# A change to a kernel

A Trainium2 kernel in raw Bass. Each change is traced through the code before it is run; then its result is given, and at the end why.

## The inputs

From the reference program:

~~~python
kernel_name = 'mk_dlrm_tower_d1_rec_r8_5dce54'
~~~

The reference program's inputs, by name, type and shape:

~~~text
dense_ctx: float32 [2048, 16]
ids: int32 [2048, 32]
tbl_0: float32 [1250, 256]
tbl_1: float32 [1000, 256]
tbl_2: float32 [1000, 256]
tbl_3: float32 [1000, 256]
tbl_4: float32 [12500, 256]
tbl_5: float32 [1250, 256]
tbl_6: float32 [1250, 256]
tbl_7: float32 [1000, 256]
tbl_8: float32 [12500, 256]
tbl_9: float32 [1000, 256]
tbl_10: float32 [1250, 256]
tbl_11: float32 [1000, 256]
tbl_12: float32 [12500, 256]
tbl_13: float32 [1000, 256]
tbl_14: float32 [1000, 256]
tbl_15: float32 [1000, 256]
tbl_16: float32 [12500, 256]
tbl_17: float32 [12500, 256]
tbl_18: float32 [1250, 256]
tbl_19: float32 [1000, 256]
tbl_20: float32 [1000, 256]
tbl_21: float32 [1000, 256]
tbl_22: float32 [12500, 256]
tbl_23: float32 [1250, 256]
tbl_24: float32 [1250, 256]
tbl_25: float32 [1000, 256]
tbl_26: float32 [1000, 256]
tbl_27: float32 [12500, 256]
tbl_28: float32 [1000, 256]
tbl_29: float32 [12500, 256]
tbl_30: float32 [1000, 256]
tbl_31: float32 [1000, 256]
W_top1: float32 [512, 512]
b_top1: float32 [512]
W_top2: float32 [512, 256]
b_top2: float32 [256]
W_top3: float32 [256, 1]
~~~

## The kernel

This version passes the check below. Lines that stand in the diff are not repeated here, as marked.

~~~python
import concourse.bass as bass
from concourse import mybir
# ... lines 3 to 8 stand in the diff
B = 2048
N = 32
D = 256
C = 16
H1 = 512
# ... lines 14 to 40 stand in the diff
            return stack.enter_context(nc.sbuf_tensor(name, shape, dt))
        def ps(name):
# ... lines 43 to 335 stand in the diff
        "b2": np.ascontiguousarray(np.asarray(b_top2).reshape(K2, P).T),
        "w3": np.ascontiguousarray(np.asarray(W_top3).reshape(K2, P).T),
    }
    nc = bacc.Bacc("TRN2", target_bir_lowering=False, num_devices=1)
    args = [nc.dram_tensor(n, a.shape, mybir.dt.from_np(a.dtype), kind="ExternalInput").ap()
            for n, a in arrays.items()]
    y = nc.dram_tensor("y", (1, B), F32, kind="ExternalOutput").ap()
    dlrm_tower(nc, *args, y)
    result = run_bass_kernel_spmd(nc, [arrays], core_ids=[0])
    return result.results[0]["y"].reshape(B, 1)
~~~

## The check

Each version is built for the chip and then run in the instruction-level simulator with its race detector on. The run must end, and the outputs must be finite and agree with the reference within bounds. A version can fail by a data race, a semaphore race, a deadlock, NaN or inf, wrong values, a read of memory that it has not written, or a refusal by the build. The simulator fills memory that was never written with NaN and refuses most reads of bytes that still belong to an earlier tile. The race detector takes semaphore waits and drains, with what follows from them, as order. Queue order serves between TensorE's matmuls and transposes, except in the row-tile case below; on another engine it does not order a compute instruction's write after an earlier compute instruction's read, whatever the distance. It also counts as data races, when nothing orders them, two engines on one PSUM bank and 32-partition quadrant, reads included; two matmuls from different row tiles of one tiling mode into one bank and quadrant; and two Pool instructions in which different Q7 cores both read or both write the same 16 partitions, the cores being counted from each operand's start partition. A wait on an engine's compute instruction covers its earlier compute instructions. Most reads of SBUF or PSUM bytes last written under another tensor's name are refused, padding included.

## Change 1, to the kernel above

~~~diff
--- before.py
+++ after.py
@@ -3,6 +3,8 @@
 from concourse.alu_op_type import AluOpType as ALU
 from contextlib import ExitStack
 F32 = mybir.dt.float32
+F32R = mybir.dt.float32r
+I32 = mybir.dt.int32
 U32 = mybir.dt.uint32
 ACT = mybir.ActivationFunctionType
 P = 128
@@ -14,27 +16,45 @@
 H2 = 256
 PAIRS = N * (N - 1) // 2
 FEAT = PAIRS + C
-SPT = P // N
-TPQ = 4
-TILES = B // SPT
-QUADS = TILES // TPQ
-GROUP = 512
-GROUPS = B // GROUP
-QPG = QUADS // GROUPS
-TPG = TILES // GROUPS
-RING = 8
-ROUNDS = QUADS // RING
-RPG = QPG // RING
-HALF = RPG // 2
+PAIR_AT = [r * (2 * N - r - 1) // 2 for r in range(N)]
 KD = D // P
 KF = FEAT // P
 K1 = H1 // P
 K2 = H2 // P
-PAIR_AT = [r * (2 * N - r - 1) // 2 for r in range(N)]
-T1_BANKS = N // TPQ
+NM = 2
+NG = N - NM
+VM = 1000
+KV = -(-VM // P)
+V_LAST = VM - (KV - 1) * P
+STEP = 64
+FPG = P // STEP
+TILES = NG // FPG
+STEPS = B // STEP
+BANKS = 4
+BANK = [4, 4, 4, TILES - 12]
+BLOCKS = STEP * N // P
+BPQ = 4
+SPB = P // N
+GROUP = 512
+GROUPS = B // GROUP
+SPG = GROUP // STEP
+BPG = GROUP // SPB
+UPG = SPG * BANKS
+PPG = 2 * NM
+HOTS = KV // 2
+WHOLE, EARLY, LATE = (0, BPG), (0, 96), (96, 32)
 A0 = {"t1": 0, "t2": 4, "l1": 6, "l2": 8, "l3": 9, "all": 10}
 A1 = {"t1": 0, "t2": 4, "l1": 6, "l2": 8, "all": 9}
-def dlrm_tower(nc, table, ids, base, ident, ctx_rows, w1, b1, w2, b2, w3, y):
+BETWEEN = -1
+DENSE_PLAN = ([("t1", n, BETWEEN) for n in range(8)] + [("t2", k, 1 + k) for k in range(4)]
+              + [("l1", m, u) for m, u in enumerate((7, 9, 13, 15))]
+              + [("l2", 0, 18), ("l2", 1, 20), ("l3", 0, 22)])
+EARLY_PLAN = ([("t1", n, 24 + n // 3) for n in range(8)] + [("t2", k, 27 + k // 2) for k in range(4)]
+              + [("l1", m, u) for m, u in enumerate((29, 29, 30, 30))]
+              + [("l2", 0, 31), ("l2", 1, 31), ("l3", 0, 31)])
+SELECT_PLAN = [("hot", p * HOTS + c, 6 * p + c) for p in range(PPG) for c in range(HOTS)] + \
+              [("sel", p, 6 * p + HOTS + 1) for p in range(PPG)]
+def dlrm_tower(nc, table, ids, base, ident, tab_m, ids_m, chunk_row, ctx_rows, w1, b1, w2, b2, w3, y):
     stack = ExitStack()
     with stack:
         def sb(name, shape, dt=F32):
@@ -43,293 +63,419 @@
             return stack.enter_context(nc.psum_tensor(name, [P, 512], F32))
         def sem(name):
             return stack.enter_context(nc.semaphore(name))
-        ids_sb = sb("ids_sb", [P, TILES], mybir.dt.int32)
-        base_sb = sb("base_sb", [P, 1])
+        ids_sb = sb("ids_sb", [P, STEPS * TILES], I32)
+        base_sb = sb("base_sb", [P, TILES])
         ident_sb = sb("ident_sb", [P, P])
-        ctx_sb = sb("ctx_sb", [P, GROUPS, SPT, C])
+        chunk_row_sb = sb("chunk_row_sb", [P, KV])
+        ids_m_sb = sb("ids_m_sb", [P, NM, B], I32)
+        ctx_sb = sb("ctx_sb", [P, GROUPS, SPB, C])
         w1_sb = sb("w1_sb", [P, KF, H1])
         b1_sb = sb("b1_sb", [P, K1])
         w2_sb = sb("w2_sb", [P, K1, H2])
         b2_sb = sb("b2_sb", [P, K2])
         w3_sb = sb("w3_sb", [P, K2])
-        row_at = sb("row_at", [P, RING * TPQ], U32)
-        rows = sb("rows", [P, RING, TPQ, D])
-        rows_t = sb("rows_t", [P, 2, KD, TPQ * P])
-        gram = sb("gram", [P, N, TPG])
-        feat = sb("feat", [P, SPT, FEAT])
+        row_at = sb("row_at", [P, 2, TILES], U32)
+        rows = sb("rows", [P, 2, TILES, D])
+        rows_t = sb("rows_t", [P, 2, KD, STEP * N])
+        tab_hi = sb("tab_hi", [P, NM, KV, D], F32R)
+        tab_lo = sb("tab_lo", [P, NM, KV, D], F32R)
+        hot = sb("hot", [P, HOTS, GROUP], F32R)
+        sel_t = sb("sel_t", [P, GROUPS, KD, NM, GROUP])
+        gram = sb("gram", [P, N, BPG])
+        tab_raw = gram[:, :, :].rearrange("p a b -> p (a b)").rearrange(
+            "p (f c d) -> p f c d", f=NM, c=KV)
+        feat = sb("feat", [P, SPB, FEAT])
+        h1 = feat
         feat_t = sb("feat_t", [P, KF, GROUP])
-        h1 = sb("h1", [P, K1, GROUP])
-        h2 = sb("h2", [P, K2, GROUP])
+        h2 = feat_t
         y_sb = sb("y_sb", [1, B])
-        turn_ps = [[ps(f"turn_ps{i}{k}") for k in range(KD)] for i in range(2)]
+        turn_ps = [ps(f"turn_ps{k}") for k in range(KD)]
         gram_ps = [ps(f"gram_ps{i}") for i in range(2)]
         dense_ps = [ps(f"dense_ps{i}") for i in range(2)]
-        ids_in = sem("ids_in")
-        ident_in = sem("ident_in")
-        consts_in = sem("consts_in")
+        sel_ps = [ps(f"sel_ps{k}") for k in range(KD)]
+        ids_in, ids_rest_in, ident_in = sem("ids_in"), sem("ids_rest_in"), sem("ident_in")
+        tab_in = [sem(f"tab_in{f}") for f in range(NM)]
+        ids_m_in, consts_in = sem("ids_m_in"), sem("consts_in")
         staged = sem("staged")
         slots_taken = sem("slots_taken")
-        landed = [sem(f"landed{s}") for s in range(RING)]
-        turned = sem("turned")
-        rows_t_dve = sem("rows_t_dve")
-        rows_t_act = sem("rows_t_act")
+        landed = [sem(f"landed{i}") for i in range(2 * BANKS)]
+        turned = [sem(f"turned{k}") for k in range(KD)]
+        kept = [sem(f"kept{k}") for k in range(KD)]
         gram_done = sem("gram_done")
         gram_kept = sem("gram_kept")
-        full0, full1 = sem("full0"), sem("full1")
-        done0, done1 = sem("done0"), sem("done1")
+        split_hi, split_lo = sem("split_hi"), sem("split_lo")
+        hot_done = sem("hot_done")
+        sel_done = sem("sel_done")
+        sel_kept = sem("sel_kept")
+        full = [sem(f"full{i}") for i in range(2)]
+        done = [sem(f"done{i}") for i in range(2)]
+        act_went_on = sem("act_went_on")
         stored = sem("stored")
+        first_of = [A0, A1]
+        def bank_view(c):
+            f0 = sum(BANK[:c]) * FPG
+            return slice(f0, f0 + BANK[c] * FPG)
         block = stack.enter_context(nc.Block())
         @block.sync
         def _(sp):
-            sp.dma_start(ids_sb[:, :], ids).then_inc(ids_in, 16)
+            early = 2 * TILES
+            sp.dma_start(ids_sb[:, 0:early], ids[:, 0:early]).then_inc(ids_in, 16)
             sp.dma_start(base_sb[:, :], base).then_inc(ids_in, 16)
             sp.dma_start(ident_sb[:, :], ident).then_inc(ident_in, 16)
+            for f in range(NM):
+                sp.dma_start(tab_raw[:, f, 0:KV - 1, :],
+                             tab_m[f, 0:(KV - 1) * P, :].rearrange("(c p) d -> p c d", p=P)
+                             ).then_inc(tab_in[f], 16)
+                sp.dma_start(tab_raw[0:V_LAST, f, KV - 1, :], tab_m[f, (KV - 1) * P:VM, :]
+                             ).then_inc(tab_in[f], 16)
+                if f == 0:
+                    sp.dma_start(chunk_row_sb[:, :], chunk_row).then_inc(ids_m_in, 16)
+                    sp.dma_start(ids_m_sb[:, :, 0:GROUP], ids_m[:, 0:GROUP].partition_broadcast(P)
+                                 ).then_inc(ids_m_in, 16)
+            sp.dma_start(ids_sb[:, early:], ids[:, early:]).then_inc(ids_rest_in, 16)
+            sp.dma_start(ids_m_sb[:, :, GROUP:], ids_m[:, GROUP:].partition_broadcast(P)
+                         ).then_inc(consts_in, 16)
             sp.dma_start(ctx_sb[:, :, :, :],
-                         ctx_rows.rearrange("(g t) (s c) -> t g s c", t=TPG, c=C)).then_inc(consts_in, 16)
+                         ctx_rows.rearrange("(g t) (s c) -> t g s c", t=BPG, c=C)).then_inc(consts_in, 16)
             sp.dma_start(w1_sb[:, :, :], w1.rearrange("(k p) n -> p k n", p=P)).then_inc(consts_in, 16)
             sp.dma_start(w2_sb[:, :, :], w2.rearrange("(k p) n -> p k n", p=P)).then_inc(consts_in, 16)
             sp.dma_start(b1_sb[:, :], b1).then_inc(consts_in, 16)
             sp.dma_start(b2_sb[:, :], b2).then_inc(consts_in, 16)
             sp.dma_start(w3_sb[:, :], w3).then_inc(consts_in, 16)
-            sp.wait_ge(done0, A0["all"] * GROUPS)
+            sp.wait_ge(done[0], A0["all"] * (GROUPS + 1))
             sp.dma_start(y, y_sb[:, :]).then_inc(stored, 16)
             sp.wait_ge(stored, 16)
         @block.gpsimd
         def _(pool):
-            with pool.Fori(0, ROUNDS) as r:
-                for s in range(RING):
-                    pool.wait_ge(staged, r * RING + (s + 1))
-                    pool.sem_inc(slots_taken, 1)
-                    for t in range(TPQ):
-                        at = s * TPQ + t
-                        nc.gpsimd.indirect_dma_start(
-                            out=rows[:, s, t, :], out_offset=None, in_=table,
-                            in_offset=bass.IndirectOffsetOnAxis(ap=row_at[:, at:at + 1], axis=0),
-                        ).then_inc(landed[s], 16)
+            with pool.Fori(0, STEPS // 2) as r:
+                for par in range(2):
+                    for c in range(BANKS):
+                        pool.wait_ge(staged, r * (2 * BANKS) + (par * BANKS + c + 1))
+                        pool.sem_inc(slots_taken, 1)
+                        for t in range(4 * c, 4 * c + BANK[c]):
+                            nc.gpsimd.indirect_dma_start(
+                                out=rows[:, par, t, :], out_offset=None, in_=table,
+                                in_offset=bass.IndirectOffsetOnAxis(ap=row_at[:, par, t:t + 1], axis=0),
+                            ).then_inc(landed[par * BANKS + c], 16)
         @block.tensor
         def _(pe):
-            def turn(s, rnd, q):
-                pe.wait_ge(landed[s], rnd * (16 * TPQ) + 16 * TPQ)
+            def turn(par, c, rnd, n):
+                pe.wait_ge(landed[par * BANKS + c], rnd * (16 * BANK[c]) + 16 * BANK[c])
+                for k in range(KD):
+                    if not isinstance(n, int) or n > 0:
+                        pe.wait_ge(kept[k], n)
+                    for t in range(BANK[c]):
+                        last = nc.tensor.transpose(turn_ps[k][:, t * P:(t + 1) * P],
+                                                   rows[:, par, 4 * c + t, k * P:(k + 1) * P],
+                                                   ident_sb[:, :])
+                    last.then_inc(turned[k], 1)
+            def multiply(par, c, q):
+                if c == 0:
+                    for k in range(KD):
+                        pe.wait_ge(kept[k], q + BANKS)
                 if not isinstance(q, int) or q >= 2:
-                    pe.wait_ge(rows_t_dve, q - 1)
-                    pe.wait_ge(rows_t_act, q - 1)
-                for k in range(KD):
-                    for t in range(TPQ):
-                        last = nc.tensor.transpose(turn_ps[s % 2][k][:, t * P:(t + 1) * P],
-                                                   rows[:, s, t, k * P:(k + 1) * P], ident_sb[:, :])
-                last.then_inc(turned, 1)
-            def gram_of(s, q, first=False):
-                pe.wait_ge(rows_t_dve, q + 1)
-                pe.wait_ge(rows_t_act, q + 1)
-                if not first:
                     pe.wait_ge(gram_kept, q - 1)
-                for t in range(TPQ):
+                for b in range(BPQ):
                     for k in range(KD):
-                        x = rows_t[:, s % 2, k, t * P:(t + 1) * P]
-                        last = nc.tensor.matmul(gram_ps[s % 2][:, t * P:(t + 1) * P], x, x,
+                        at = (c * BPQ + b) * P
+                        x = rows_t[:, par, k, at:at + P]
+                        last = nc.tensor.matmul(gram_ps[c % 2][:, b * P:(b + 1) * P], x, x,
                                                 start=(k == 0), stop=(k == KD - 1))
                 last.then_inc(gram_done, 1)
-            def pair(s, rnd, first=False):
-                q = rnd * RING + s
-                if s + 1 < RING:
-                    turn(s + 1, rnd, q + 1)
+            def select(piece, g):
+                f, half = divmod(piece, 2)
+                pe.wait_ge(hot_done, g * (PPG * HOTS) + (piece + 1) * HOTS)
+                if isinstance(g, int) and g == 0 and half == 0:
+                    pe.wait_ge(split_lo, 2 * f + 2)
+                if half == 0 and (f or not isinstance(g, int) or g):
+                    pe.wait_ge(sel_kept, g * NM + f)
+                for k in range(KD):
+                    for c in range(HOTS):
+                        v = half * HOTS + c
+                        rows_v = V_LAST if v == KV - 1 else P
+                        for tab in (tab_hi, tab_lo):
+                            last = nc.tensor.matmul(
+                                sel_ps[k][:, :], tab[0:rows_v, f, v, k * P:(k + 1) * P],
+                                hot[0:rows_v, c, :], start=(v == 0 and tab is tab_hi),
+                                stop=(v == KV - 1 and tab is tab_lo))
+                last.then_inc(sel_done, 1)
+            def dense(kind, n, d, part):
+                i = n % 2
+                end = part[0] + part[1]
+                cols = SPB * part[1]
+                if kind == "t1":
+                    if n == 0:
+                        pe.wait_ge(gram_kept, quads_of(d, part))
+                    if n > 1 or not isinstance(d, int) or d > 0:
+                        pe.wait_ge(done[i], d * first_of[i]["all"] + n // 2)
+                    for c in range(4):
+                        j = n * 4 + c
+                        if j < N - 1:
+                            last = nc.tensor.transpose(dense_ps[i][0:end, c * P:(c + 1) * P],
+                                                       gram[:, j, 0:end], ident_sb[:, :])
+                elif kind == "t2":
+                    for b in range(2):
+                        pe.wait_ge(done[b], d * first_of[b]["all"] + (first_of[b]["t2"] + n // 2))
+                    for c in range(SPB):
+                        last = nc.tensor.transpose(dense_ps[i][:, c * P:c * P + end],
+                                                   feat[0:end, c, n * P:(n + 1) * P],
+                                                   ident_sb[0:end, 0:end])
+                elif kind == "l1":
+                    for b in range(2):
+                        pe.wait_ge(done[b], d * first_of[b]["all"] + (first_of[b]["l1"] + n // 2))
+                    for k in range(KF):
+                        last = nc.tensor.matmul(dense_ps[i][:, 0:cols], w1_sb[:, k, n * P:(n + 1) * P],
+                                                feat_t[:, k, 0:cols], start=(k == 0), stop=(k == KF - 1))
+                elif kind == "l2":
+                    for b in range(2):
+                        pe.wait_ge(done[b], d * first_of[b]["all"] + first_of[b]["l2"])
+                    for k in range(K1):
+                        last = nc.tensor.matmul(dense_ps[i][:, 0:cols], w2_sb[:, k, n * P:(n + 1) * P],
+                                                h1[:, k, 0:cols], start=(k == 0), stop=(k == K1 - 1))
                 else:
-                    turn(0, rnd + 1, q + 1)
-                gram_of(s, q, first)
-            def rounds(g, start, end):
-                with pe.Fori(start, end) as i:
-                    for s in range(RING):
-                        pair(s, g * RPG + i)
-            def dense_front(g):
-                pe.wait_ge(gram_kept, g * QPG + QPG)
-                for n in range(T1_BANKS):
-                    if n % 2 == 0 and (n or not isinstance(g, int) or g):
-                        pe.wait_ge(done0, g * A0["all"] + (A0["t1"] + n // 2))
-                    if n % 2 == 1 and (n > 1 or not isinstance(g, int) or g):
-                        pe.wait_ge(done1, g * A1["all"] + (A1["t1"] + n // 2))
-                    for c in range(TPQ):
-                        j = n * TPQ + c
-                        if j < N - 1:
-                            last = nc.tensor.transpose(dense_ps[n % 2][:, c * P:(c + 1) * P],
-                                                       gram[:, j, :], ident_sb[:, :])
-                    last.then_inc((full0, full1)[n % 2], 1)
-                for k in range(KF):
-                    pe.wait_ge(done0, g * A0["all"] + (A0["t2"] + k // 2))
-                    pe.wait_ge(done1, g * A1["all"] + (A1["t2"] + k // 2))
-                    for c in range(SPT):
-                        last = nc.tensor.transpose(dense_ps[k % 2][:, c * P:(c + 1) * P],
-                                                   feat[:, c, k * P:(k + 1) * P], ident_sb[:, :])
-                    last.then_inc((full0, full1)[k % 2], 1)
-            def dense_back(g):
-                for m in range(K1):
-                    pe.wait_ge(done0, g * A0["all"] + (A0["l1"] + m // 2))
-                    pe.wait_ge(done1, g * A1["all"] + (A1["l1"] + m // 2))
-                    for k in range(KF):
-                        last = nc.tensor.matmul(dense_ps[m % 2][:, :], w1_sb[:, k, m * P:(m + 1) * P],
-                                                feat_t[:, k, :], start=(k == 0), stop=(k == KF - 1))
-                    last.then_inc((full0, full1)[m % 2], 1)
-                pe.wait_ge(done0, g * A0["all"] + A0["l2"])
-                pe.wait_ge(done1, g * A1["all"] + A1["l2"])
-                for m in range(K2):
-                    for k in range(K1):
-                        last = nc.tensor.matmul(dense_ps[m % 2][:, :], w2_sb[:, k, m * P:(m + 1) * P],
-                                                h1[:, k, :], start=(k == 0), stop=(k == K1 - 1))
-                    last.then_inc((full0, full1)[m % 2], 1)
-                pe.wait_ge(done0, g * A0["all"] + A0["l3"])
-                pe.wait_ge(done1, g * A1["all"] + A1["all"])
-                for k in range(K2):
-                    last = nc.tensor.matmul(dense_ps[0][0:1, :], w3_sb[:, k:k + 1], h2[:, k, :],
-                                            start=(k == 0), stop=(k == K2 - 1))
-                last.then_inc(full0, 1)
+                    pe.wait_ge(done[0], d * A0["all"] + A0["l3"])
+                    pe.wait_ge(done[1], d * A1["all"] + A1["all"])
+                    for k in range(K2):
+                        last = nc.tensor.matmul(dense_ps[0][0:1, 0:cols], w3_sb[:, k:k + 1],
+                                                h2[:, k, 0:cols], start=(k == 0), stop=(k == K2 - 1))
+                last.then_inc(full[i], 1)
+            def group(g, plan):
+                for u in range(UPG):
+                    i, c = divmod(u, BANKS)
+                    if not (isinstance(g, int) and g == GROUPS - 1 and i == SPG - 1):
+                        turn((i + 1) % 2, c, g * (SPG // 2) + (i + 1) // 2, g * UPG + (u + BANKS))
+                    if u == 0:
+                        for kind, n, d, part in plan.get(BETWEEN, ()):
+                            dense(kind, n, d, part)
+                    multiply(i % 2, c, g * UPG + u)
+                    for kind, n, d, part in plan.get(u, ()):
+                        if kind == "sel":
+                            select(n, g + 1)
+                        elif kind != "hot":
+                            dense(kind, n, d, part)
             pe.wait_ge(ident_in, 16)
-            turn(0, 0, 0)
-            for s in range(RING):
-                pair(s, 0, first=(s < 2))
-            rounds(0, 1, RPG)
-            pe.wait_ge(consts_in, 16 * 6)
-            dense_front(0)
+            for p in range(PPG):
+                select(p, 0)
+            for c in range(BANKS):
+                turn(0, c, 0, c)
+            group(0, plan_of(0))
+            pe.wait_ge(consts_in, 16 * 7)
             with pe.Fori(1, GROUPS - 1) as g:
-                rounds(g, 0, HALF)
-                dense_back(g - 1)
-                rounds(g, HALF, RPG)
-                dense_front(g)
-            rounds(GROUPS - 1, 0, HALF)
-            dense_back(GROUPS - 2)
-            rounds(GROUPS - 1, HALF, RPG - 1)
-            for s in range(RING - 1):
-                pair(s, ROUNDS - 1)
-            gram_of(RING - 1, QUADS - 1)
-            dense_front(GROUPS - 1)
-            dense_back(GROUPS - 1)
+                group(g, plan_of(g))
+            group(GROUPS - 1, plan_of(GROUPS - 1))
+            for kind, n, _ in DENSE_PLAN:
+                dense(kind, n, GROUPS, LATE)
         @block.vector
         def _(dve):
-            def keep_turned(s, q):
-                dve.wait_ge(turned, q + 1)
-                nc.vector.tensor_copy(rows_t[:, s % 2, 1, :], turn_ps[s % 2][1][:, :]).then_inc(rows_t_dve, 1)
-            def stage(s, q):
-                nc.vector.tensor_scalar(row_at[:, s * TPQ:(s + 1) * TPQ], ids_sb[:, bass.ds(q * TPQ, TPQ)],
-                                        base_sb[:, 0:1], None, ALU.add).then_inc(staged, 1)
-            def keep_gram(s, q, tile):
+            def keep_turned(par, c, n):
+                dve.wait_ge(turned[1], n + 1)
+                nc.vector.tensor_copy(
+                    rows_t[:, par, 1, :].rearrange("p (s f) -> p f s", f=N)[:, bank_view(c), :],
+                    turn_ps[1][:, 0:BANK[c] * P].rearrange("p (f s) -> p f s", s=STEP)).then_inc(kept[1], 1)
+            def stage(par, c, step):
+                nc.vector.tensor_tensor(row_at[:, par, 4 * c:4 * c + BANK[c]],
+                                        ids_sb[:, bass.ds(step * TILES + 4 * c, BANK[c])],
+                                        base_sb[:, 4 * c:4 * c + BANK[c]], ALU.add).then_inc(staged, 1)
+            def keep_gram(c, q, first_block):
                 dve.wait_ge(gram_done, q + 1)
-                for c in range(SPT):
-                    block_ps = gram_ps[s % 2][c * N:(c + 1) * N, :].rearrange("p (t x) -> p t x", t=TPQ)
+                for s in range(SPB):
+                    own = gram_ps[c % 2][s * N:(s + 1) * N, :].rearrange("p (b x) -> p b x", b=BPQ)
                     last = nc.vector.tensor_copy(
-                        gram[c * N:(c + 1) * N, :, bass.ds(tile, TPQ)].rearrange("p j t -> p t j"),
-                        block_ps[:, :, c * N:(c + 1) * N])
+                        gram[s * N:(s + 1) * N, :, first_block:first_block + BPQ].rearrange("p j b -> p b j"),
+                        own[:, :, s * N:(s + 1) * N])
                 last.then_inc(gram_kept, 1)
-            def rounds(g, start, end):
-                with dve.Fori(start, end) as i:
-                    for s in range(RING):
-                        q = g * QPG + i * RING + s
-                        keep_turned(s + 1, q + 1)
-                        stage(s, q + RING)
-                        keep_gram(s, q, i * (RING * TPQ) + s * TPQ)
-            def dense_front(g):
-                for n in range(0, T1_BANKS, 2):
-                    dve.wait_ge(full0, g * A0["all"] + (A0["t1"] + n // 2 + 1))
+            def build_hot(chunk, number, g):
+                f, v = divmod(chunk, KV)
+                c = v % HOTS
+                if c == 0 and (not isinstance(number, int) or number > 0):
+                    dve.wait_ge(sel_done, number)
+                nc.vector.tensor_scalar(hot[:, c, :], ids_m_sb[:, f, bass.ds(g * GROUP, GROUP)],
+                                        chunk_row_sb[:, v:v + 1], None, ALU.is_equal).then_inc(hot_done, 1)
+            def dense(kind, n, d, part, g):
+                if n % 2:
+                    return
+                cols = SPB * part[1]
+                blocks = slice(part[0], part[0] + part[1])
+                dve.wait_ge(full[0], d * A0["all"] + (A0[kind] + n // 2 + 1))
+                if kind == "t1":
                     if n == 0:
-                        nc.vector.tensor_copy(feat[:, :, PAIRS:FEAT], ctx_sb[:, g, :, :])
-                    for c in range(TPQ):
-                        r = n * TPQ + c
-                        src = dense_ps[0][:, c * P:(c + 1) * P].rearrange("p (s i) -> p s i", s=SPT)
-                        last = nc.vector.tensor_copy(feat[:, :, PAIR_AT[r]:PAIR_AT[r] + N - 1 - r],
+                        nc.vector.tensor_copy(feat[blocks, :, PAIRS:FEAT], ctx_sb[blocks, g, :, :])
+                    for c in range(4):
+                        r = n * 4 + c
+                        src = dense_ps[0][blocks, c * P:(c + 1) * P].rearrange("p (s i) -> p s i", s=SPB)
+                        last = nc.vector.tensor_copy(feat[blocks, :, PAIR_AT[r]:PAIR_AT[r] + N - 1 - r],
                                                      src[:, :, r + 1:N])
-                    last.then_inc(done0, 1)
-                for k in range(0, KF, 2):
-                    dve.wait_ge(full0, g * A0["all"] + (A0["t2"] + k // 2 + 1))
-                    nc.vector.tensor_copy(feat_t[:, k, :], dense_ps[0][:, :]).then_inc(done0, 1)
-            def dense_back(g):
-                for m in range(0, K1, 2):
-                    dve.wait_ge(full0, g * A0["all"] + (A0["l1"] + m // 2 + 1))
-                    nc.vector.tensor_scalar(h1[:, m, :], dense_ps[0][:, :], b1_sb[:, m:m + 1], 0.0,
-                                            ALU.add, ALU.max).then_inc(done0, 1)
-                dve.wait_ge(full0, g * A0["all"] + (A0["l2"] + 1))
-                nc.vector.tensor_scalar(h2[:, 0, :], dense_ps[0][:, :], b2_sb[:, 0:1], 0.0,
-                                        ALU.add, ALU.max).then_inc(done0, 1)
-                dve.wait_ge(full0, g * A0["all"] + (A0["l3"] + 1))
-                nc.vector.tensor_copy(
-                    y_sb[0:1, bass.ds(g * GROUP, GROUP)].rearrange("p (t s) -> p s t", s=SPT),
-                    dense_ps[0][0:1, :].rearrange("p (s t) -> p s t", s=SPT)).then_inc(done0, 1)
+                elif kind == "t2":
+                    last = nc.vector.tensor_copy(
+                        feat_t[:, n, 0:cols].rearrange("p (s b) -> p s b", s=SPB),
+                        dense_ps[0][:, :].rearrange("p (s b) -> p s b", s=SPB)[:, :, blocks])
+                elif kind == "l1":
+                    last = nc.vector.tensor_scalar(h1[:, n, 0:cols], dense_ps[0][:, 0:cols],
+                                                   b1_sb[:, n:n + 1], 0.0, ALU.add, ALU.max)
+                elif kind == "l2":
+                    last = nc.vector.tensor_scalar(h2[:, n, 0:cols], dense_ps[0][:, 0:cols],
+                                                   b2_sb[:, n:n + 1], 0.0, ALU.add, ALU.max)
+                else:
+                    last = nc.vector.tensor_copy(
+                        y_sb[0:1, bass.ds(g * GROUP + part[0] * SPB, cols)].rearrange(
+                            "p (b s) -> p s b", s=SPB),
+                        dense_ps[0][0:1, 0:cols].rearrange("p (s b) -> p s b", s=SPB))
+                last.then_inc(done[0], 1)
+            def group(g, plan):
+                for u in range(UPG):
+                    i, c = divmod(u, BANKS)
+                    last_group = isinstance(g, int) and g == GROUPS - 1
+                    if not (last_group and i == SPG - 1):
+                        keep_turned((i + 1) % 2, c, g * UPG + (u + BANKS))
+                    if not (last_group and i + 3 >= SPG):
+                        stage((i + 1) % 2, c, g * SPG + (i + 3))
+                    if u == 0:
+                        for kind, n, d, part in plan.get(BETWEEN, ()):
+                            dense(kind, n, d, part, d)
+                    keep_gram(c, g * UPG + u, u * BPQ)
+                    for kind, n, d, part in plan.get(u, ()):
+                        if kind == "hot":
+                            build_hot(n, (g + 1) * PPG + n // HOTS, g + 1)
+                        elif kind != "sel":
+                            dense(kind, n, d, part, d if part is WHOLE else GROUPS - 1)
             dve.wait_ge(ids_in, 32)
-            nc.vector.tensor_scalar(row_at[:, :], ids_sb[:, 0:RING * TPQ], base_sb[:, 0:1], None,
-                                    ALU.add).then_inc(staged, RING)
-            keep_turned(0, 0)
-            rounds(0, 0, RPG)
-            dve.wait_ge(consts_in, 16 * 6)
-            dense_front(0)
+            for par in range(2):
+                nc.vector.tensor_tensor(row_at[:, par, :], ids_sb[:, par * TILES:(par + 1) * TILES],
+                                        base_sb[:, :], ALU.add).then_inc(staged, BANKS)
+            dve.wait_ge(ids_m_in, 32)
+            for p in range(PPG):
+                f, half = divmod(p, 2)
+                if half == 0:
+                    for chunks, valid in ((slice(0, KV - 1), P), (slice(KV - 1, KV), V_LAST)):
+                        dve.wait_ge(split_hi, 2 * f + (1 if valid == P else 2))
+                        nc.vector.tensor_tensor(tab_lo[0:valid, f, chunks, :], tab_raw[0:valid, f, chunks, :],
+                                                tab_hi[0:valid, f, chunks, :].bitcast(F32),
+                                                ALU.subtract).then_inc(split_lo, 1)
+                for c in range(HOTS):
+                    build_hot(p * HOTS + c, p, 0)
+            dve.wait_ge(ids_rest_in, 16)
+            for c in range(BANKS):
+                keep_turned(0, c, c)
+                stage(0, c, 2)
+            dve.wait_ge(consts_in, 16 * 7)
+            group(0, plan_of(0))
             with dve.Fori(1, GROUPS - 1) as g:
-                rounds(g, 0, HALF)
-                dense_back(g - 1)
-                rounds(g, HALF, RPG)
-                dense_front(g)
-            rounds(GROUPS - 1, 0, HALF)
-            dense_back(GROUPS - 2)
-            rounds(GROUPS - 1, HALF, RPG - 1)
-            for s in range(RING):
-                q = (ROUNDS - 1) * RING + s
-                if s + 1 < RING:
-                    keep_turned(s + 1, q + 1)
-                keep_gram(s, q, (RPG - 1) * RING * TPQ + s * TPQ)
-            dense_front(GROUPS - 1)
-            dense_back(GROUPS - 1)
+                group(g, plan_of(g))
+            group(GROUPS - 1, plan_of(GROUPS - 1))
+            for kind, n, _ in DENSE_PLAN:
+                dense(kind, n, GROUPS, LATE, GROUPS - 1)
         @block.scalar
         def _(act):
-            def keep_turned(s, q):
-                act.wait_ge(turned, q + 1)
-                nc.scalar.copy(rows_t[:, s % 2, 0, :], turn_ps[s % 2][0][:, :]).then_inc(rows_t_act, 1)
-            def rounds(g, start, end):
-                with act.Fori(start, end) as i:
-                    for s in range(RING):
-                        keep_turned(s + 1, g * QPG + i * RING + (s + 1))
-            def dense_front(g):
-                for n in range(1, T1_BANKS, 2):
-                    act.wait_ge(full1, g * A1["all"] + (A1["t1"] + n // 2 + 1))
-                    for c in range(TPQ):
-                        r = n * TPQ + c
+            def keep_turned(par, c, n, g, i):
+                act.wait_ge(turned[0], n + 1)
+                last = nc.scalar.copy(
+                    rows_t[:, par, 0, :].rearrange("p (s f) -> p f s", f=N)[:, bank_view(c), :],
+                    turn_ps[0][:, 0:BANK[c] * P].rearrange("p (f s) -> p f s", s=STEP))
+                if c == BANKS - 1:
+                    if i == 0:
+                        act.wait_ge(sel_kept, g * NM + NM)
+                        act.sem_inc(act_went_on, 1)
+                    last = nc.scalar.copy(
+                        rows_t[:, par, :, :].rearrange("p k (s f) -> p k f s", f=N)[:, :, NG:N, :],
+                        sel_t[:, bass.ds(g, 1), :, :, i * STEP:(i + 1) * STEP].rearrange(
+                            "p g k f s -> p (g k) f s"))
+                last.then_inc(kept[0], 1)
+            def keep_selected(f, g, number):
+                act.wait_ge(sel_done, number * 2 + 2)
+                act.sem_inc(act_went_on, 1)
+                for k in range(KD):
+                    last = nc.scalar.copy(
+                        sel_t[:, bass.ds(g, 1), k, f, :].rearrange("p g s -> p (g s)"), sel_ps[k][:, :])
+                last.then_inc(sel_kept, 1)
+            def dense(kind, n, d, part):
+                if n % 2 == 0:
+                    return
+                cols = SPB * part[1]
+                blocks = slice(part[0], part[0] + part[1])
+                act.wait_ge(full[1], d * A1["all"] + (A1[kind] + n // 2 + 1))
+                if kind == "t1":
+                    for c in range(4):
+                        r = n * 4 + c
                         if r < N - 1:
-                            src = dense_ps[1][:, c * P:(c + 1) * P].rearrange("p (s i) -> p s i", s=SPT)
-                            last = nc.scalar.copy(feat[:, :, PAIR_AT[r]:PAIR_AT[r] + N - 1 - r],
+                            src = dense_ps[1][blocks, c * P:(c + 1) * P].rearrange("p (s i) -> p s i", s=SPB)
+                            last = nc.scalar.copy(feat[blocks, :, PAIR_AT[r]:PAIR_AT[r] + N - 1 - r],
                                                   src[:, :, r + 1:N])
-                    last.then_inc(done1, 1)
-                for k in range(1, KF, 2):
-                    act.wait_ge(full1, g * A1["all"] + (A1["t2"] + k // 2 + 1))
-                    nc.scalar.copy(feat_t[:, k, :], dense_ps[1][:, :]).then_inc(done1, 1)
-            def dense_back(g):
-                for m in range(1, K1, 2):
-                    act.wait_ge(full1, g * A1["all"] + (A1["l1"] + m // 2 + 1))
-                    nc.scalar.activation(h1[:, m, :], dense_ps[1][:, :], ACT.Relu,
-                                         bias=b1_sb[:, m:m + 1]).then_inc(done1, 1)
-                act.wait_ge(full1, g * A1["all"] + (A1["l2"] + 1))
-                nc.scalar.activation(h2[:, 1, :], dense_ps[1][:, :], ACT.Relu,
-                                     bias=b2_sb[:, 1:2]).then_inc(done1, 1)
-            keep_turned(0, 0)
-            rounds(0, 0, RPG)
-            act.wait_ge(consts_in, 16 * 6)
-            dense_front(0)
+                elif kind == "t2":
+                    last = nc.scalar.copy(
+                        feat_t[:, n, 0:cols].rearrange("p (s b) -> p s b", s=SPB),
+                        dense_ps[1][:, :].rearrange("p (s b) -> p s b", s=SPB)[:, :, blocks])
+                elif kind == "l1":
+                    last = nc.scalar.activation(h1[:, n, 0:cols], dense_ps[1][:, 0:cols], ACT.Relu,
+                                                bias=b1_sb[:, n:n + 1])
+                else:
+                    last = nc.scalar.activation(h2[:, n, 0:cols], dense_ps[1][:, 0:cols], ACT.Relu,
+                                                bias=b2_sb[:, n:n + 1])
+                last.then_inc(done[1], 1)
+            def group(g, plan):
+                for u in range(UPG):
+                    i, c = divmod(u, BANKS)
+                    if not (isinstance(g, int) and g == GROUPS - 1 and i == SPG - 1):
+                        at = (g, i + 1) if i + 1 < SPG else (g + 1, 0)
+                        keep_turned((i + 1) % 2, c, g * UPG + (u + BANKS), *at)
+                    if u == 0:
+                        for kind, n, d, part in plan.get(BETWEEN, ()):
+                            dense(kind, n, d, part)
+                    for kind, n, d, part in plan.get(u, ()):
+                        if kind == "sel":
+                            if n % 2:
+                                keep_selected(n // 2, g + 1, (g + 1) * NM + n // 2)
+                        elif kind != "hot":
+                            dense(kind, n, d, part)
+            for f in range(NM):
+                act.wait_ge(tab_in[f], 32)
+                for chunks, valid in ((slice(0, KV - 1), P), (slice(KV - 1, KV), V_LAST)):
+                    nc.scalar.copy(tab_hi[0:valid, f, chunks, :], tab_raw[0:valid, f, chunks, :]
+                                   ).then_inc(split_hi, 1)
+            for f in range(NM):
+                keep_selected(f, 0, f)
+            for c in range(BANKS):
+                keep_turned(0, c, c, 0, 0)
+            act.wait_ge(consts_in, 16 * 7)
+            group(0, plan_of(0))
             with act.Fori(1, GROUPS - 1) as g:
-                rounds(g, 0, HALF)
-                dense_back(g - 1)
-                rounds(g, HALF, RPG)
-                dense_front(g)
-            rounds(GROUPS - 1, 0, HALF)
-            dense_back(GROUPS - 2)
-            rounds(GROUPS - 1, HALF, RPG - 1)
-            for s in range(1, RING):
-                keep_turned(s, (ROUNDS - 1) * RING + s)
-            dense_front(GROUPS - 1)
-            dense_back(GROUPS - 1)
+                group(g, plan_of(g))
+            group(GROUPS - 1, plan_of(GROUPS - 1))
+            for kind, n, _ in DENSE_PLAN:
+                dense(kind, n, GROUPS, LATE)
+def plan_of(g):
+    pieces = []
+    if not isinstance(g, int):
+        pieces = [(k, n, u, g - 1, WHOLE) for k, n, u in DENSE_PLAN]
+    elif g == GROUPS - 1:
+        pieces = [(k, n, u, g - 1, WHOLE) for k, n, u in DENSE_PLAN]
+        pieces += [(k, n, u, g, EARLY) for k, n, u in EARLY_PLAN]
+    if not isinstance(g, int) or g < GROUPS - 1:
+        pieces += [(k, n, u, None, None) for k, n, u in SELECT_PLAN]
+    plan = {}
+    for kind, n, unit, d, part in pieces:
+        plan.setdefault(unit, []).append((kind, n, d, part))
+    return plan
+def quads_of(d, part):
+    if isinstance(d, int) and d >= GROUPS - 1:
+        return (GROUPS - 1) * UPG + (part[0] + part[1]) // BPQ
+    return d * UPG + UPG
 def kernel(dense_ctx, ids, W_top1, b_top1, W_top2, b_top2, W_top3, **tables):
     import numpy as np
     import concourse.bacc as bacc
     from concourse.bass_utils import run_bass_kernel_spmd
-    parts = [np.asarray(tables[f"tbl_{f}"]) for f in range(N)]
+    parts = [np.asarray(tables[f"tbl_{f}"]) for f in range(NG)]
     first = np.cumsum([0] + [t.shape[0] for t in parts[:-1]])
+    ids = np.asarray(ids)
     arrays = {
         "table": np.concatenate(parts, axis=0),
-        "ids": np.ascontiguousarray(np.asarray(ids).reshape(TILES, SPT * N).T),
-        "base": np.tile(first, SPT).reshape(P, 1).astype(np.float32),
+        "ids": np.ascontiguousarray(ids[:, :NG].reshape(STEPS, STEP, TILES, FPG)
+                                    .transpose(3, 1, 0, 2).reshape(P, STEPS * TILES)),
+        "base": np.repeat(first.reshape(TILES, FPG).T, STEP, axis=0).astype(np.float32),
         "ident": np.eye(P, dtype=np.float32),
-        "ctx_rows": np.asarray(dense_ctx).reshape(TILES, SPT * C),
+        "tab_m": np.stack([np.asarray(tables[f"tbl_{f}"]) for f in range(NG, N)]),
+        "ids_m": np.ascontiguousarray(ids[:, NG:].T),
+        "chunk_row": (np.arange(KV)[None, :] * P + np.arange(P)[:, None]).astype(np.float32),
+        "ctx_rows": np.asarray(dense_ctx).reshape(B // SPB, SPB * C),
         "w1": np.asarray(W_top1),
         "b1": np.ascontiguousarray(np.asarray(b_top1).reshape(K1, P).T),
         "w2": np.asarray(W_top2),
~~~

### Trace

1. Hunks in order.
 - Constants: `NM = 2`, NG = 30, KV = 8, V_LAST = 104, TILES = 15, STEPS = 32, `BANK` = 4,4,4,3, SPB = 4, BPG = 128, UPG = 32, PPG = 4, HOTS = 4, and three plans.
 - Buffers: `tab_hi`, `tab_lo`, `hot` in F32R, `sel_t`, `ids_m_sb`, `chunk_row_sb`; `tab_raw` is a view of `gram`, `h1 = feat`, `h2 = feat_t`; PSUM is turn 2, gram 2, dense 2, sel 2.
 - Sync: the tables and ids arrive in parts. Pool: gathers by step and bank.
 - PE: `turn`, `multiply`, `select`, `dense`, `group`. DVE and ACT: matching evacuations.
 - Host: new layouts of ids, base and the last two tables.

2. Space, in bytes per partition. ids 1920, base 60, ident 512, chunk_row 32, ids_m 16384, ctx 1024, w1 8192, w2 4096, b1/b2/w3 32, row_at 120: 32372. rows 30720 gives 63092; rows_t 32768 gives 95860; the two tables 32768 give 128628; hot 8192 gives 136820; sel_t 32768 gives 169588; gram 16384 gives 185972; feat and feat_t 16384 give 202356; y_sb 8192 gives 210548. The Trainium skill's SBUF page leaves about 208 KiB, 212992. Even with small tensors padded, about 2.3 KB remains. PSUM is exactly 8 banks.

3. Layout. `transpose(3, 1, 0, 2)` makes the partition f*64+s; base repeats each offset 64 times, which matches. A turned bank holds columns (f s) and goes to rows_t as (s f) at features 8c onward; bank 3 gives 24 to 29. ACT adds 30 and 31 from `sel_t`. A block of 128 columns is 4 samples by 32 features, 16 blocks a step, 4 per unit. Gram blocks land at u*4 to u*4+3. Correct.

4. Are ids staged and gathered in step? Two initial writes raise `staged` to 8, `stage(0, c, 2)` to 12, group 0 covers steps 3 to 10, groups 1 and 2 cover 11 to 26, the last i = 0..4 covers 27 to 31: 128 in all. Pool's last wait is 15*8+8 = 128. Columns 30 on are read only after `ids_rest_in`.

5. Can `stage` overwrite row_at, or a gather overwrite rows, too early? `stage` follows `dve.wait_ge(turned[1], n + 1)`; those transposes waited for `landed`, and k = 1 is issued after k = 0, so both reads of rows are covered. `landed` for bank 3 counts 48 a round through `16 * BANK[c]`. Rounds: step g*8+i+1 gives `g * (SPG // 2) + (i + 1) // 2`; at i = 7 that is g*4+4, right.

6. turn_ps has one bank per k. Turn number n waits `kept[k]` ≥ n, that is, all n earlier evacuations. For c = 3 ACT raises `kept[0]` only on the second copy, which covers the first. `multiply` at c = 0 waits for q+4: the first trip 4, a middle q = 40 waits for 44, the last step q = 124 waits for 128. Total turns are 32*4 = 128. ACT's write of features 30 and 31 in both k touches bytes disjoint from DVE's features 0 to 29.

7. rows_t reuse: step j+1 writes the half that step j-1's matmuls read. The evacuating wait on `turned` covers these earlier PE instructions. gram_ps alternates on c, and `gram_kept` ≥ q-1 frees the bank used two quads before.

8. `tab_raw` inside `gram`: does a keep_gram write race with the split's reads? DVE's queue alone would not order it. PE's `select` waits `split_lo` ≥ 2 and 4, then does the gram matmul, and DVE waits on `gram_done`; ACT's reads are covered because DVE waited on `split_hi`. The chain holds. Only partitions 0 to 103 of chunk 7 are loaded, and every reader uses `V_LAST`.

9. Selection. The F32R operands are written as F32R by ACT copy, `subtract` and `is_equal`; hi plus lo recovers the fp32 value. At number p DVE waits `sel_done` ≥ p before refilling the four hot slots; PE waits `hot_done` ≥ g*16+(piece+1)*4. `sel_kept` ≥ 2g+f guards the restart of sel_ps, and ACT waits for 2*number+2, both halves. At start: piece 0 needs 4 hots and split_lo 2, piece 2 needs `sel_kept` 1, which needs pieces 0 and 1: no cycle. One start flag per bank, the other matmuls going to other banks, so accumulation survives between halves. With 104 rows the row tile is still the full one.

10. Is sel_t ready? At i = 0 ACT waits `sel_kept` ≥ 2g+2; group g+1 is selected by unit 23 and first used at unit 31. ids_m columns past 512 are read only after `consts_in` reaches 112, the 7 DMAs.

11. Dense counts. done[0] gets 4+2+2+1+1 = 10, done[1] 9. With d = 0..3 and LATE at d = 4 the final is 50, which is `A0["all"] * (GROUPS + 1)`. A t1 transpose of d waits for everything of d-1. l1 waits for 6+n//2, l2 for 8, l3 for 9 and 9; each dense_ps bank is evacuated first.

12. The aliases are the sharpest question. l1 writes `h1` over feat; PE's l1 matmuls waited for all t2 evacuations, so t2's reads are complete. l2 writes `h2` over feat_t after all l1 matmuls, covered through `full`. The next t1 writes feat only after l3's done, hence after l2 read h1.

13. EARLY and LATE. At u = 24, t1 waits `quads_of` = 96+24 = 120, units 0 to 23, blocks 0 to 95. PE reads gram 0:96 while DVE writes 96 and up: disjoint. LATE waits for 128. LATE's t2 reads feat[0:128], where partitions 0 to 95 hold EARLY's h1: written, finite, of the same tensor, and their columns are dropped by `[:, :, blocks]`. Partitions 96 to 127 are rewritten by LATE's t1 first. Starts at 0 and 96 with 96 and 32 partitions stay within the quadrants. y columns 384 to 511 of the last group come from LATE.

14. gram reuse between groups: t1 runs at BETWEEN, before multiply of unit 0; keep_gram waits for that multiply, so every t1 read, ACT's odd pieces included, precedes it. Within a unit PE turns before it blocks on dense, and DVE and ACT evacuate that turn before their dense pieces: no deadlock.

15. Operands: row_at's int32 plus fp32 sum stays below 2^24. The `(g s)` merge has a size-1 g; whether the builder objects is not shown. That and the SBUF margin are the remaining doubts. The riskiest access is h1 over feat, closed by l1's wait `first_of[b]["l1"] + n // 2`. The forecast is a pass.

Verdict before the run: it passes the check (chance of passing: 82 in 100).

### Result

The version passed the check.

## Why change 1 passed

A near version failed with a data race:

~~~text
RaceCondition: Single-core race (core 0)
WRITE(gram) without proper synchronization with prior op READ(gram) which is PE instruction #671, but this WRITE is only synchronized with PE instructions through #670.
Prior Instruction I-1077 :  PE Matmult wait:S[done0]>=R[PE_tmp_1074] out=[dt.float32@dense_ps0_set:[[512, 128], [1, 128]]] in=[dt.float32@ident_sb_set:[[128, 128], [1, 128]], dt.float32@gram_set:[[4096, 128], [1, 128]]] start_tensor_calc=True stop_tensor_calc=True is_transpose=True tile_size=(128, 128) tile_position=(0, 0) 
[cut]
~~~

From that version to this one (the hunks that bear on the fault; one other is left out):

~~~diff
--- before.py
+++ after.py
@@ -46,10 +46,8 @@
 A0 = {"t1": 0, "t2": 4, "l1": 6, "l2": 8, "l3": 9, "all": 10}
 A1 = {"t1": 0, "t2": 4, "l1": 6, "l2": 8, "all": 9}
-DENSE_PLAN = ([("t1", n, n) for n in range(8)] + [("t2", k, u) for k, u in enumerate((9, 10, 12, 13))]
-              + [("l1", m, u) for m, u in enumerate((15, 19, 21, 25))]
-              + [("l2", 0, 26), ("l2", 1, 27), ("l3", 0, 29)])
-DENSE_SOON = ([("t1", n, n) for n in range(8)] + [("t2", k, 8 + k) for k in range(4)]
-              + [("l1", m, u) for m, u in enumerate((12, 14, 16, 18))]
-              + [("l2", 0, 20), ("l2", 1, 21), ("l3", 0, 22)])
+BETWEEN = -1
+DENSE_PLAN = ([("t1", n, BETWEEN) for n in range(8)] + [("t2", k, 1 + k) for k in range(4)]
+              + [("l1", m, u) for m, u in enumerate((7, 9, 13, 15))]
+              + [("l2", 0, 18), ("l2", 1, 20), ("l3", 0, 22)])
 EARLY_PLAN = ([("t1", n, 24 + n // 3) for n in range(8)] + [("t2", k, 27 + k // 2) for k in range(4)]
               + [("l1", m, u) for m, u in enumerate((29, 29, 30, 30))]
@@ -247,4 +245,7 @@
                     if not (isinstance(g, int) and g == GROUPS - 1 and i == SPG - 1):
                         turn((i + 1) % 2, c, g * (SPG // 2) + (i + 1) // 2, g * UPG + (u + BANKS))
+                    if u == 0:
+                        for kind, n, d, part in plan.get(BETWEEN, ()):
+                            dense(kind, n, d, part)
                     multiply(i % 2, c, g * UPG + u)
                     for kind, n, d, part in plan.get(u, ()):
@@ -329,4 +330,7 @@
                     if not (last_group and i + 3 >= SPG):
                         stage((i + 1) % 2, c, g * SPG + (i + 3))
+                    if u == 0:
+                        for kind, n, d, part in plan.get(BETWEEN, ()):
+                            dense(kind, n, d, part, d)
                     keep_gram(c, g * UPG + u, u * BPQ)
                     for kind, n, d, part in plan.get(u, ()):
@@ -441,5 +448,5 @@
         pieces = [(k, n, u, g - 1, WHOLE) for k, n, u in DENSE_PLAN]
     elif g == GROUPS - 1:
-        pieces = [(k, n, u, g - 1, WHOLE) for k, n, u in DENSE_SOON]
+        pieces = [(k, n, u, g - 1, WHOLE) for k, n, u in DENSE_PLAN]
         pieces += [(k, n, u, g, EARLY) for k, n, u in EARLY_PLAN]
     if not isinstance(g, int) or g < GROUPS - 1:
~~~

The easiest break is `gram`. It has one buffer, and group g's `keep_gram` overwrites blocks `u * BPQ` onward while group g-1's t1 transposes still need all 128 blocks.

What holds it: in PE's `group`, at `u == 0`, all eight t1 pieces (`BETWEEN`) are issued before `multiply(i % 2, c, g * UPG + u)`. DVE's first `keep_gram` does `dve.wait_ge(gram_done, q + 1)`, incremented by that multiply. By the check's rule a wait on an engine's compute instruction covers its earlier compute instructions, so every t1 read precedes the first overwrite. DVE evacuates the even t1 pieces before that `keep_gram`, so PE's waits on `done` can be met.

The near version put t1 piece n at unit n, after that unit's multiply. DVE's `keep_gram` of the unit then waited only for the multiply. The message fits: the gram write is synchronized "only" through PE #670, while the read #671 is a transpose of `gram_set` into `dense_ps0_set`. The writing line is not named; it is likely `keep_gram`. Beyond the race, that order lets new blocks replace old ones before t1 reads them. `plan_of` moved the last group from `DENSE_SOON`, which had the same t1 units, to `DENSE_PLAN`.

On a chip. No chip run of this version is shown, and a pass in the simulator leaves that open.

The trace in hindsight. The forecast was right. Step 14 decided it: t1 at `BETWEEN` precedes unit 0's multiply, whose `gram_done` gates `keep_gram`. Step 13 has one false statement, "partitions 0 to 95 hold EARLY's h1": `cols` is 384 for EARLY, so only columns 0 to 383 of each `feat` slice hold h1, and columns 384 to 511 keep EARLY's feat. They are written and finite, so its conclusion stands. Step 15 ranked h1 over feat as riskiest; the near run shows `gram` reuse broke. The pass settles two open doubts for the build: the SBUF total, 210548 of about 212,800 bytes before padding, and the size-1 `(g s)` merge.

To carry over. When one engine's compute instructions that read a single buffer are spread over the next pass that refills it, check that every read is issued no later than that engine's compute instruction whose semaphore the refilling write waits for.
